# A change to a kernel

A Trainium2 kernel in raw Bass. Each change is traced through the code before it is run; then its result is given, and at the end why.

## The inputs

From the reference program:

~~~python
kernel_name = 'mk_early_fusion_d1_tok_img1024_r4_bdf444'
~~~

The reference program's inputs, by name, type and shape:

~~~text
x: float32 [64, 3, 84, 84]
txt: float32 [64, 77, 256]
L0_tok_pixel_masks: float32 [4, 1, 168, 168]
L0_tok_conv_w: float32 [256, 3, 14, 14]
L0_tok_class_emb: float32 [256]
L0_tok_la_ln_q_g: float32 [256]
L0_tok_la_ln_q_b: float32 [256]
L0_tok_la_wq: float32 [256, 256]
L0_tok_la_ln_kv_g: float32 [256]
L0_tok_la_ln_kv_b: float32 [256]
L0_tok_la_wkv: float32 [256, 512]
L0_tok_la_proj_w: float32 [256, 256]
L0_tok_la_proj_b: float32 [256]
L0_tok_ga_ln_q_g: float32 [256]
L0_tok_ga_ln_q_b: float32 [256]
L0_tok_ga_wq: float32 [256, 256]
L0_tok_ga_ln_kv_g: float32 [256]
L0_tok_ga_ln_kv_b: float32 [256]
L0_tok_ga_wkv: float32 [256, 512]
L0_tok_ga_proj_w: float32 [256, 256]
L0_tok_ga_proj_b: float32 [256]
L0_tok_mod_w: float32 [256, 256]
L0_tok_mod_b: float32 [256]
L0_attn_w_qkv: float32 [768, 256]
L0_attn_b_qkv: float32 [768]
L0_attn_w_out: float32 [256, 256]
L0_attn_b_out: float32 [256]
L0_ffn_w_gate: int32 [768, 256]
L0_ffn_w_up: int32 [768, 256]
L0_ffn_w_down: int32 [256, 768]
~~~

## The kernel

This version passes the check below. Parts that the changes do not touch are left out, as marked.

~~~python
import math
from contextlib import ExitStack
import concourse.bass as bass
from concourse import mybir
F32 = mybir.dt.float32
F32R = mybir.dt.float32r
I32 = mybir.dt.int32
ALU = mybir.AluOpType
ACT = mybir.ActivationFunctionType
AX = mybir.AxisListType
P = 128
C = 256
CK = C // P
B = 64
H8, DH = 8, 32
WIN = 9
NW = 4
RT = B * NW // P
NT = RT * WIN
KP, KN = 118, 5
PATCH = 3 * 14 * 14
KL = PATCH - KP * (KN - 1)
TOK_SCALE = C ** -0.5
LN_EPS = 1e-5
TXT = 77
S = NW + 1 + TXT
T = B * S
NH, HD = 16, 16
HID = 768
HK = HID // P
G = 8
NG = B // G
TG = G * S
HALF = TG // 2
SH = G // 2
ROWS = [0, 128, 256, 384, 512, TG - P]
NR = len(ROWS)
PAIR = 2 * S
SC = NH * S
VD = HD + 1
VS = 32
VW = (NH - 1) * VD + VS
COS_EPS = 1e-7
POWER = -3.2
HALF_PI = 1.5707963267948966
# ... lines 46 to 48 left out
SCALE_Q = 1.0 / 127.0
LN_EXP = "natural_log_exp_and_others"
SIG_ATAN = "sigmoid_and_others"
class Names:
    def __init__(self, nc, stack):
        self.nc, self.stack = nc, stack
    def sb(self, name, *shape, dt=F32):
        return self.stack.enter_context(self.nc.sbuf_tensor(name, [P, *shape], dt))
    def sem(self, name):
        return self.stack.enter_context(self.nc.semaphore(name))
# ... lines 59 to 72 left out
def tokenizer(nc, a, w, ps, h_all):
    with ExitStack() as stack:
        mem = Names(nc, stack)
        sb, sem = mem.sb, mem.sem
# ... lines 77 to 81 left out
        def late(*shape):
            n = math.prod(shape)
            view = patches[:].rearrange("p k n -> p (k n)")[:, used[0]:used[0] + n]
            used[0] += n
            assert used[0] <= KN * NT * P
            names = "abc"[:len(shape)]
            spec = f"p ({' '.join(names)}) -> p {' '.join(names)}"
            return view.rearrange(spec, **dict(zip(names[:-1], shape[:-1])))
# ... lines 90 to 115 left out
        lo = late(RT, C)
# ... lines 117 to 146 left out
        proj_done, lo_ready, lo_tr, lo_T = sem("proj_done"), sem("lo_ready"), sem("lo_tr"), sem("lo_T")
# ... lines 148 to 159 left out
        def cols(bank, c, n):
            return ps[:, bank, c:c + n]
        @block.sync
        def _(sync):
            def patch_load(j):
                c0, c1 = j * WIN * P, (j + 1) * WIN * P
                sync.dma_start(patches[0:KP, 0:KN - 1, c0:c1],
                               a["patches"][0:KP * (KN - 1), c0:c1].rearrange("(k p) n -> p k n", p=KP)
                               ).then_inc(patches_loaded[j], 16)
                sync.dma_start(patches[0:KL, KN - 1, c0:c1], a["patches"][KP * (KN - 1):PATCH, c0:c1]
                               ).then_inc(patches_loaded[j], 16)
            sync.dma_start(conv_w[0:KP, 0:KN - 1, :],
                           a["conv_w"][0:KP * (KN - 1), :].rearrange("(k p) n -> p k n", p=KP)).then_inc(conv_loaded, 16)
            sync.dma_start(conv_w[0:KL, KN - 1, :], a["conv_w"][KP * (KN - 1):PATCH, :]).then_inc(conv_loaded, 16)
            patch_load(0)
            patch_load(1)
            sync.dma_start(h_all[:, NW + 1:S, :], a["txt"]).then_inc(txt_copied, 16)
            sync.wait_ge(patch_ready, RT)
            for j in range(RT):
                for hx in range(2):
                    sync.dma_start(h_all[:, 2 * j + hx, :], patch_out[64 * hx:64 * hx + B, j, :]).then_inc(tok_stored, 16)
            sync.wait_ge(cls_ready, 1)
            sync.dma_start(h_all[:, NW, :], cls_out[0:B, :]).then_inc(tok_stored, 16)
            sync.wait_ge(tok_stored, 16 * (2 * RT + 1))
            sync.wait_ge(txt_copied, 16)
        @block.gpsimd
        def _(pool):
            pool.memset(ones[:], 1.0).then_inc(consts, 1)
            pool.dma_start(w.ident[:], a["ident"]).then_inc(weights_loaded, 16)
            pool.dma_start(pick[:], a["pick"]).then_inc(weights_loaded, 16)
            for dst, src in ((wkv[:], a["la_wkv"]), (wq[:], a["la_wq"]), (gwq[:], a["ga_wq"]), (wproj[:], a["la_proj_w"]),
                             (mod[:], a["mod_w"]), (gwkv[:], a["ga_wkv"]), (gproj[:], a["ga_proj_w"])):
                pool.dma_start(dst, src.rearrange("(k p) n -> p k n", p=P)).then_inc(weights_loaded, 16)
            pool.dma_start(gains[:], a["gains"]).then_inc(weights_loaded, 16)
            pool.dma_start(rows[0:1], a["rows"]).then_inc(weights_loaded, 16)
            pool.dma_start(cls_in[:], a["class_emb"].partition_broadcast(P)).then_inc(weights_loaded, 16)
            for dst, src in ((w.qk[:], a["w_qk"]), (w.v[:], a["w_v"]), (w.out[:], a["w_out"]),
                             (gu_int[:, :, 0:HID], a["w_gate"]), (gu_int[:, :, HID:2 * HID], a["w_up"]),
                             (d_int, a["w_down"])):
                if src is a["w_gate"]:
                    pool.wait_ge(conv_done, NT)
                pool.dma_start(dst, src.rearrange("(k p) n -> p k n", p=P)).then_inc(main_loaded, 16)
            pool.dma_start(w.q_bias[:], a["b_qk"]).then_inc(main_loaded, 16)
            pool.dma_start(w.head_row[:], a["head_row"]).then_inc(main_loaded, 16)
            pool.dma_start(w.head_sum[:], a["head_sum"]).then_inc(main_loaded, 16)
            pool.dma_start(w.v_bias[:], a["b_v"].partition_broadcast(P)).then_inc(main_loaded, 16)
            pool.dma_start(w.out_bias[:], a["b_out"].partition_broadcast(P)).then_inc(main_loaded, 16)
            pool.wait_ge(kv_ready, WIN)
            for j in range(RT):
                t0, t1 = j * WIN, (j + 1) * WIN
                pool.wait_ge(kv_ready, t1)
                pool.wait_ge(q_ready, j + 1)
                pool.wait_ge(tr_done, t1)
                pool.tensor_tensor(hat[:, t0:t1, :], kv[:, t0:t1, 0:C],
                                   q[:, j:j + 1, :].to_broadcast([P, WIN, C]), ALU.mult).then_inc(qk_prod, 1)
            for j in range(RT):
                t0, t1 = j * WIN, (j + 1) * WIN
                pool.wait_ge(p_ready, j + 1)
                pool.tensor_tensor(
                    hat[:, t0:t1, :].rearrange("p n (h d) -> p (n h) d", d=DH),
                    kv[:, t0:t1, C:2 * C].rearrange("p n (h d) -> p n h d", d=DH),
                    s[:, j, :, :].unsqueeze(3).to_broadcast([P, WIN, H8, DH]), ALU.mult).then_inc(pv_prod, 1)
            for j in range(RT):
                pool.wait_ge(gkv_ready, j + 1)
                pool.wait_ge(gq_ready, 1)
                pool.tensor_tensor(gprod[:, j, :], gkv[:, j, 0:C], gq[:], ALU.mult).then_inc(gk_prod, 1)
            for j in range(RT):
                pool.wait_ge(gp_ready, j + 1)
                pool.tensor_tensor(gprod[:, j, :].rearrange("p (h d) -> p h d", d=DH),
                                   gkv[:, j, C:2 * C].rearrange("p (h d) -> p h d", d=DH),
                                   gp[:, j, :].unsqueeze(2).to_broadcast([P, H8, DH]), ALU.mult).then_inc(gv_prod, 1)
        @block.scalar
        def _(act):
            act.preload_act_table_set(LN_EXP)
            act_count = [0]
            def rsqrt(dst, var, got, n, done):
                act.wait_ge(got, n)
                act.activation(dst, var, ACT.Ln, bias=LN_EPS).then_inc(act_step, 1)
                act_count[0] += 1
                act.wait_ge(act_step, act_count[0])
                act.activation(dst, dst, ACT.Exp, scale=-0.5).then_inc(done, 1)
            def evac_pe(t):
                act.wait_ge(conv_done, t + 1)
                act.activation(pe[:, t, :], cols(t % 4, 0, C), ACT.Copy).then_inc(pe_ready, 1)
            def evac_kv(t):
                act.wait_ge(kv_done, t + 1)
                act.activation(kv[:, t, :], cols(6 + t % 2, 0, 2 * C), ACT.Copy).then_inc(kv_ready, 1)
            for t in range(WIN):
                evac_pe(t)
            rsqrt(rstd[:, 0:WIN], mv[:, 0:WIN, 1], mv_ready, 1, rstd_ready)
            rsqrt(rrs[:, 0:1], rmv[:, 0, 1:2], red_mv_ready, 1, red_rstd_ready)
            rsqrt(crs[:], cmv[:, 1:2], cls_mv_ready, 1, cls_rstd_ready)
            for t in range(WIN, NT):
                evac_pe(t)
            rsqrt(rstd[:, WIN:NT], mv[:, WIN:NT, 1], mv_ready, 2, rstd_ready)
            rsqrt(rrs[:, 1:2], rmv[:, 1, 1:2], red_mv_ready, 2, red_rstd_ready)
            for t in range(NT):
                evac_kv(t)
            for j in range(RT):
                act.wait_ge(q_done, j + 1)
                act.activation(q[:, j, :], cols(j, 0, C), ACT.Copy, scale=TOK_SCALE).then_inc(q_ready, 1)
            act.wait_ge(gq_done, 1)
            act.activation(gq[:], cols(2, 0, C), ACT.Copy, scale=TOK_SCALE).then_inc(gq_ready, 1)
            for j in range(RT):
                act.wait_ge(s_ready, j + 1)
                act.activation(s[:, j], s[:, j], ACT.Exp).then_inc(e_ready, 1)
            for j in range(RT):
                rsqrt(lrs[:, j:j + 1], lmv[:, j, 1:2], lo_mv_ready, j + 1, lo_rstd_ready)
            for j in range(RT):
                act.wait_ge(patch_done, j + 1)
                act.activation(patch_out[:, j, :], cols(2 + j, 0, C), ACT.Copy).then_inc(patch_ready, 1)
            for j in range(RT):
                act.wait_ge(gkv_done, j + 1)
                act.activation(gkv[:, j, :], cols(4 + j, 0, 2 * C), ACT.Copy).then_inc(gkv_ready, 1)
            act.wait_ge(gs_T, 1)
            act.activation(gsT[0:H8, :], gsT[0:H8, :], ACT.Exp).then_inc(ge_ready, 1)
        @block.vector
        def _(dve):
            count = [0]
            def link(ins):
                count[0] += 1
                ins.then_inc(dve_step, 1)
                dve.wait_ge(dve_step, count[0])
            def step(ins):
                count[0] += 1
                ins.then_inc(dve_step, 1)
            def stats(st_, mv_, x, done):
                link(dve.bn_stats(st_, x))
                dve.bn_aggr(mv_, st_).then_inc(done, 1)
            def patch_stats(j):
                for t in range(j * WIN, (j + 1) * WIN):
                    dve.wait_ge(pe_ready, t + 1)
                    step(dve.bn_stats(st[:, t, :], pe[:, t, :]))
                dve.wait_ge(dve_step, count[0])
                for t in range(j * WIN, (j + 1) * WIN):
                    last = dve.bn_aggr(mv[:, t, :], st[:, t, :])
                    step(last) if t < (j + 1) * WIN - 1 else last.then_inc(mv_ready, 1)
            def patch_hats(j):
                dve.wait_ge(rstd_ready, j + 1)
                dve.wait_ge(mv_ready, j + 1)
                for t in range(j * WIN, (j + 1) * WIN):
                    dve.tensor_scalar(hat[:, t, :], pe[:, t, :], mv[:, t, 0:1], rstd[:, t:t + 1],
                                      ALU.subtract, ALU.mult).then_inc(hat_done, 1)
            def window_mean(j):
                link(dve.tensor_reduce(red[:, j, :], pe[:, j * WIN:(j + 1) * WIN, :].rearrange("p n c -> p c n"),
                                       AX.X, ALU.add))
                link(dve.tensor_scalar(red[:, j, :], red[:, j, :], 1.0 / WIN, None, ALU.mult))
                stats(rst[:, j, :], rmv[:, j, :], red[:, j, :], red_mv_ready)
            def gained(dst, bank, c0, gb):
                for c in range(CK):
                    ins = dve.tensor_scalar(dst[:, c, :], cols(bank, c0 + c * P, P), gains[:, gb, c:c + 1],
                                            gains[:, gb + 1, c:c + 1], ALU.mult, ALU.add)
                    if c < CK - 1:
                        step(ins)
                return ins
            def kvT_tile(t):
                dve.wait_ge(tr_done, t + 1)
                if t >= 4:
                    dve.wait_ge(kv_done, t - 3)
                gained(kvT[:, t % 4], 4 + t % 2, 0, 2).then_inc(kvT_ready, 1)
# ... lines 320 to 369 left out
            for j in range(RT):
                dve.wait_ge(proj_done, j + 1)
                dve.tensor_tensor(lo[:, j, :], cols(j, 0, C), red[:, j, :], ALU.add).then_inc(lo_ready, 1)
                dve.wait_ge(lo_ready, j + 1)
                stats(lst[:, j, :], lmv[:, j, :], lo[:, j, :], lo_mv_ready)
            for j in range(RT):
# ... lines 376 to 393 left out
            dve.tensor_tensor(gsT[0:H8, :].rearrange("p (w b) -> p w b", b=B),
                              scores.rearrange("p (w b) -> p w b", b=B),
                              gm[0:H8, :].unsqueeze(1).to_broadcast([H8, NW, B]), ALU.subtract).then_inc(gs_T, 1)
            dve.wait_ge(ge_ready, 1)
            link(dve.tensor_reduce(gd[0:H8, :], gsT[0:H8, :].rearrange("p (w b) -> p b w", b=B), AX.X, ALU.add))
# ... lines 399 to 415 left out
        def _(pe_):
# ... lines 417 to 425 left out
            def transposes(bank, c0, src, done):
                for c in range(CK):
                    last = pe_.transpose(cols(bank, c0 + c * P, P), src[:, c * P:(c + 1) * P], w.ident[:])
                last.then_inc(done, 1)
            def tr(t):
                pe_.wait_ge(hat_done, t + 1)
                if t >= 2:
                    pe_.wait_ge(kvT_ready, t - 1)
                transposes(4 + t % 2, 0, hat[:, t, :], tr_done)
            def product(out, lhsT, rhs, done, bias=None, m=P):
                extra = [] if bias is None else bias
                for c in range(CK):
                    last = pe_.matmul(out, lhsT[:, c, :], rhs[:, c, :], start=(c == 0),
                                      stop=(c == CK - 1 and not extra))
                for n, r in enumerate(extra):
                    last = pe_.matmul(out, ones[0:1, 0:m], rows[0:1, r, :], start=False, stop=(n == len(extra) - 1))
                last.then_inc(done, 1)
            def kv_tile(t):
                pe_.wait_ge(kvT_ready, t + 1)
                if t >= 2:
                    pe_.wait_ge(kv_ready, t - 1)
                product(cols(6 + t % 2, 0, 2 * C), kvT[:, t % 4], wkv, kv_done)
# ... lines 448 to 477 left out
            for j in range(RT):
                pe_.wait_ge(lo_ready, j + 1)
                transposes(4 + j, 0, lo[:, j, :], lo_tr)
            pe_.wait_ge(kv_ready, NT)
# ... lines 482 to 498 left out
            last.then_inc(gp_tr, 1)
            pe_.wait_ge(lo_ready, RT)
            pe_.wait_ge(gv_prod, RT)
            for c in range(CK):
# ... lines 503 to 508 left out
def transformer(nc, a, w, ps, h_all, out):
    with ExitStack() as stack:
        mem = Names(nc, stack)
        sb, sem = mem.sb, mem.sem
        h_in = sb("h_in", NR, C)
        h_bias = sb("h_bias", NR, C)
        h2 = sb("h2", NR, C)
# ... lines 516 to 520 left out
        qT, qT_lo = sb("qT", CK, 2, TG, dt=F32R), sb("qT_lo", CK, 2, TG, dt=F32R)
        kT, kT_lo = sb("kT", CK, TG, dt=F32R), sb("kT_lo", CK, TG, dt=F32R)
# ... lines 523 to 530 left out
        mass = sb("key_mass", 2, 2 * NH)
# ... lines 532 to 541 left out
        x1_ready, x2_ready = sem("x1_ready"), sem("x2_ready")
        x1_tr, x2_tr = sem("x1_tr"), sem("x2_tr")
        x1T_ready, x2T_ready = sem("x1T_ready"), sem("x2T_ready")
        v_done, v_ready = sem("v_done"), sem("v_ready")
        qk_done, sq_ready, raw_ready = sem("qk_done"), sem("sq_ready"), sem("raw_ready")
        n2_done, n2_ln, inv_ready = sem("n2_done"), sem("n2_ln"), sem("inv_ready")
        unit_ready, hi_ready, lo_ready = sem("unit_ready"), sem("hi_ready"), sem("lo_ready")
        s_done, clip_ready = sem("s_done"), sem("clip_ready")
        ln_ready, x_ready = sem("ln_ready"), sem("x_ready")
        tanh_ready, atan_ready = sem("tanh_ready"), sem("atan_ready")
        ln_g, a_ready = sem("ln_g"), sem("a_ready")
        mass_ready, rm_ready, vw_ready = sem("mass_ready"), sem("rm_ready"), sem("vw_ready")
        pv_done, outT_ready, out_tr = sem("pv_done"), sem("outT_ready"), sem("out_tr")
# ... lines 555 to 559 left out
        gu_done, sig_ready = sem("gu_done"), sem("sig_ready")
        gate_ready, hid_ready = sem("gate_ready"), sem("hid_ready")
        down_done, y_ready = sem("down_done"), sem("y_ready")
        stored = sem("stored")
        rstd_ln = sem("rstd_ln")
        block = stack.enter_context(nc.Block())
        HV = G // 2
        UNITS = 2 * HK
        JOBS = []
        for s in range(G + 1):
            if s < G:
                JOBS.append(("pv", s, 0, outT_ready, G, s))
                JOBS.append(("out", s, 0, o_ready, G, s))
            if s:
                JOBS.append(("oT", s - 1, 0, oT_ready, G, s - 1))
        JOBS += [("v", k, 1, v_ready, 4, k) for k in range(4)]
        JOBS += [("x1T", n, 2, x1T_ready, 3, n) for n in range(3)]
        JOBS += [("qk", (kind, u), 2, raw_ready if kind == "proj" else n2_ln, 8, u) for kind, u in QK_ORDER]
        JOBS += [("x2T", n, 0, x2T_ready, 3, n) for n in range(3)]
        JOBS += [("gu", (kind, u), 0, gate_ready if kind == "gate" else hid_ready, UNITS, u)
                 for u in range(UNITS) for kind in ("gate", "up")]
        JOBS += [("down", t, 0, y_ready, NR, t) for t in range(NR)]
        assert len(JOBS) % 4 == 0
        NUMBER = {(j[0], j[1]): n for n, j in enumerate(JOBS)}
        def claim(eng, it, before, now, stage, which):
            n = NUMBER[stage, which]
            bank, back, offs = 4 + n % 4, 0, now
            n -= 4
            while True:
                if n < 0:
                    if back:
                        return bank
                    n, back, offs = n + len(JOBS), 1, before
                _, _, off, read, per, i = JOBS[n]
                if off in offs:
                    eng.wait_ge(read, (it + off - back) * per + i + 1)
                    return bank
                n -= 4
        def bank(b, n, rows=P, c=0):
            return ps[0:rows, b, c:c + n]
        def iterate(eng, body):
            every = {0, 1, 2}
            body(-2, set(), {2})
            body(-1, {2}, {1, 2})
            body(0, {1, 2}, every)
            with eng.Fori(1, NG - 2) as it:
                body(it, every, every)
            body(NG - 2, every, {0, 1})
            body(NG - 1, {0, 1}, {0})
        def qk_parts(u, q, k):
            f, hf = UNIT_OF[u]
            cols = slice(hf * HALF, (hf + 1) * HALF)
            if f < CK:
                return q[:, f, :, cols], raw[:, u % 3]
            return k[:, f - CK, cols], raw[:, u % 3, 0]
        @block.sync
        def _(sync):
            rows_in = h_all.rearrange("b s c -> (b s) c")
            rows_out = out.rearrange("b s c -> (b s) c")
            def part(rows, g):
                return rows[g * TG:(g + 1) * TG] if isinstance(g, int) else rows[bass.ds(g * TG, TG)]
            def load(dst, g, done):
                rows = part(rows_in, g)
                sync.dma_start(dst[:, 0:NR - 1, :],
                               rows[0:P * (NR - 1)].rearrange("(t p) c -> p t c", p=P)).then_inc(done, 16)
                sync.dma_start(dst[:, NR - 1, :], rows[TG - P:TG]).then_inc(done, 16)
            def body(it, before, now):
                if 2 in now:
                    if 2 in before:
                        sync.wait_ge(x1_tr, (it + 2) * 3)
                    load(h_in, it + 2, h_loaded)
                if 1 in now:
                    if 0 in now:
                        sync.wait_ge(h2_ready, (it + 1) * NR)
                    load(h_bias, it + 1, hr_loaded)
                if 0 in now:
                    sync.wait_ge(y_ready, (it + 1) * NR)
                    dst = part(rows_out, it)
                    sync.dma_start(dst[0:P * (NR - 1)].rearrange("(t p) c -> p t c", p=P), h2[:, 0:NR - 1, :]
                                   ).then_inc(stored, 16)
                    rest = TG - P * (NR - 1)
                    sync.dma_start(dst[P * (NR - 1):TG], h2[P - rest:P, NR - 1, :]).then_inc(stored, 16)
            iterate(sync, body)
            sync.wait_ge(stored, 32 * NG)
        @block.gpsimd
        def _(pool):
            pool.memset(vw_all[:, :, NH * VD:VW], 0.0).then_inc(pad_ready, 1)
            def scale_values(it, k):
                pool.wait_ge(rm_ready, it * HV + k + 1)
                for s in (2 * k, 2 * k + 1):
                    last = pool.tensor_tensor(vw[0:S, s, :, 0:HD], vw[0:S, s, :, 0:HD],
                                              vw[0:S, s, :, HD:VD].to_broadcast([S, NH, HD]), ALU.mult)
                last.then_inc(vw_ready, 1)
            def difference(g, s):
                pool.wait_ge(ln_ready, g * G + s + 1)
                pool.tensor_tensor(sc[0:S, s, :], lnp[0:S, s % 3, :], sc[0:S, s, :], ALU.subtract).then_inc(x_ready, 1)
            def body(it, before, now):
                if 0 in now:
                    scale_values(it, 0)
                    scale_values(it, 1)
                for s in range(G):
                    if 0 in now and s in (1, 3):
                        scale_values(it, 2 + s // 2)
                    if 1 in now and s:
                        difference(it + 1, s - 1)
                if 1 in now:
                    difference(it + 1, G - 1)
                if 0 in now:
                    pool.wait_ge(hr_loaded, 32 * (it + 1))
                    pool.tensor_tensor(h_bias[:], h_bias[:], w.out_bias[:].unsqueeze(1).to_broadcast([P, NR, C]),
                                       ALU.add).then_inc(hb_ready, 1)
                for u in range(8 if 2 in now else 0):
                    pool.wait_ge(hi_ready, (it + 2) * 8 + u + 1)
                    (lo, x), (hi, _) = qk_parts(u, qT_lo, kT_lo), qk_parts(u, qT, kT)
                    pool.tensor_tensor(lo, x, hi, ALU.subtract).then_inc(lo_ready, 1)
            iterate(pool, body)
        @block.scalar
        def _(act):
            def rstd_order(it, which):
                if isinstance(it, int) and it < 0:
                    return it + 3
                if isinstance(it, int) and it > NG - 3:
                    return NG + it + 1
                return 2 * it + 2 + which
            def rstd(dst, mv, got, g, done, order):
                act.wait_ge(got, g + 1)
                act.activation(dst[:], mv[:, :, 1], ACT.Ln, bias=LN_EPS).then_inc(rstd_ln, 1)
                act.wait_ge(rstd_ln, order)
                act.activation(dst[:], dst[:], ACT.Exp, scale=-0.5).then_inc(done, 1)
            def logs(it, s):
                act.wait_ge(clip_ready, it * 2 * G + 2 * s + 2)
                if s >= 3:
                    act.wait_ge(x_ready, it * G + s - 2)
                act.activation(lnp[0:S, s % 3, :], sc[0:S, s, :], ACT.Ln, bias=1.0)
                act.activation(sc[0:S, s, :], sc[0:S, s, :], ACT.Ln, bias=1.0, scale=-1.0).then_inc(ln_ready, 1)
            def qk_raw(g, u):
                f, hf = UNIT_OF[u]
                b = 4 + NUMBER["qk", ("proj", u)] % 4
                act.wait_ge(qk_done, g * 8 + u + 1)
                if u >= 2:
                    act.wait_ge(n2_done, g * 8 + u - 1)
                act.activation(sq[:, u % 2, :], bank(b, HALF), ACT.Square, bias=w.q_bias[:, f:f + 1]
                               ).then_inc(sq_ready, 1)
                if u >= 3:
                    act.wait_ge(lo_ready, g * 8 + u - 2)
                if f < CK:
                    for e in range(2):
                        last = act.activation(raw[:, u % 3, e, :], bank(b, HALF), ACT.Identity,
                                              bias=w.q_bias_m[:, f, e:e + 1], scale=w.head_row[:, e:e + 1])
                else:
                    last = act.activation(raw[:, u % 3, 0, :], bank(b, HALF), ACT.Identity, bias=w.q_bias[:, f:f + 1])
                last.then_inc(raw_ready, 1)
            def qk_norm(g, u):
                b = 4 + NUMBER["qk", ("norm", u)] % 4
                act.wait_ge(n2_done, g * 8 + u + 1)
                if u >= 3:
                    act.wait_ge(unit_ready, g * 8 + u - 2)
                act.activation(inv[:, u % 3, :], bank(b, HALF), ACT.Ln, bias=N2_BIAS, scale=N2_SCALE
                               ).then_inc(n2_ln, 1)
# ... lines 719 to 721 left out
            def qk_units(g):
                for u in range(8):
                    qk_raw(g, u)
                    if u:
                        qk_norm(g, u - 1)
                qk_norm(g, 7)
            def two(k):
                return sc[0:S, 2 * k:2 * k + 2, :]
            def angle_steps(it):
                for k in range(HV):
                    act.wait_ge(x_ready, it * G + 2 * k + 2)
                    act.activation(two(k), two(k), ACT.Tanh, scale=0.25).then_inc(tanh_ready, 1)
                    yield
                for k in range(HV):
                    act.wait_ge(tanh_ready, it * HV + k + 1)
                    act.activation(two(k), two(k), ACT.Arctan).then_inc(atan_ready, 1)
                    yield
            def sigmoid(g, u):
                b = 4 + NUMBER["gu", ("gate", u)] % 4
                act.wait_ge(gu_done, g * UNITS + u + 1)
                if u >= 2:
                    act.wait_ge(gate_ready, g * UNITS + u - 1)
                act.activation(sig[:, u % 2, :], bank(b, HALF), ACT.Sigmoid).then_inc(sig_ready, 1)
            def power(it, k, exp):
                if not exp:
                    act.wait_ge(atan_ready, it * HV + k + 1)
                    act.activation(two(k), two(k), ACT.Ln, bias=1.0 + HALF_PI, scale=-2.0).then_inc(ln_g, 1)
                else:
                    act.wait_ge(ln_g, it * HV + k + 1)
                    act.activation(two(k), two(k), ACT.Exp, scale=POWER).then_inc(a_ready, 1)
            def out_turned(it, s):
                act.wait_ge(o_tr, it * G + s + 1)
                act.activation(oT[:, :, s * S:(s + 1) * S],
                               bank(4 + NUMBER["oT", s] % 4, CK * S).rearrange("p (c n) -> p c n", c=CK), ACT.Copy
                               ).then_inc(oT_ready, 1)
            def weighted_out(it, s):
                act.wait_ge(pv_done, it * G + s + 1)
                act.activation(outT[:, s % 2, :], bank(4 + NUMBER["pv", s] % 4, NH * S // 4), ACT.Copy
                               ).then_inc(outT_ready, 1)
            def body(it, before, now):
                if now == {2}:
                    act.preload_act_table_set(LN_EXP)
                for s in range(G):
                    if 0 in now:
                        weighted_out(it, s)
                    if s == 4 and 2 in now:
                        rstd(rstd1, mv1, mv1_ready, it + 2, rstd1_ready, rstd_order(it, 1))
                    if 1 in now and s:
                        logs(it + 1, s - 1)
                    if 0 in now and s:
                        out_turned(it, s - 1)
                if 1 in now:
                    logs(it + 1, G - 1)
                if 0 in now:
                    out_turned(it, G - 1)
                    rstd(rstd2, mv2, mv2_ready, it, rstd2_ready, rstd_order(it, 2))
                if 2 in now:
                    qk_units(it + 2)
                if now != {2}:
                    act.preload_act_table_set(SIG_ATAN)
                angles = angle_steps(it + 1) if 1 in now else iter(())
                next(angles, None)
                for u in range(UNITS if 0 in now else 0):
                    sigmoid(it, u)
                    if u % 3 < 2:
                        next(angles, None)
                for _ in angles:
                    pass
                if 1 in now:
                    act.preload_act_table_set(LN_EXP)
                    for k in range(HV):
                        power(it + 1, k, False)
                        if k:
                            power(it + 1, k - 1, True)
                    power(it + 1, HV - 1, True)
            iterate(act, body)
        @block.vector
        def _(dve):
            def moments(h, mv, done):
                for t in range(NR):
                    last = dve.bn_stats(stats[:, t, :], h[:, t, :])
                dve.drain()
                for t in range(NR):
                    last = dve.bn_aggr(mv[:, t, :], stats[:, t, :])
                last.then_inc(done, 1)
            def moments1(g):
                dve.wait_ge(h_loaded, 32 * (g + 1))
                moments(h_in, mv1, mv1_ready)
            def moments2(g):
                dve.wait_ge(h2_ready, NR * (g + 1))
                moments(h2, mv2, mv2_ready)
            def normalise(x, h, mv, rs, mv_got, rs_got, g, done):
                dve.wait_ge(mv_got, g + 1)
                dve.wait_ge(rs_got, g + 1)
                for t in range(NR):
                    dve.tensor_scalar(x[:, t, :], h[:, t, :], mv[:, t, 0:1], rs[:, t:t + 1],
                                      ALU.subtract, ALU.mult).then_inc(done, 1)
            def turned(xT, stage, tr, ready, g):
                for n in range(3):
                    b = 4 + NUMBER[stage, n] % 4
                    dve.wait_ge(tr, g * 3 + n + 1)
                    if n < CK:
                        dve.tensor_copy(xT[:, n, 0:4 * P], bank(b, 4 * P)).then_inc(ready, 1)
                    else:
                        tail = bank(b, 4 * P).rearrange("p (c n) -> p c n", c=CK)
                        rest = TG - 5 * P
                        dve.tensor_copy(xT[:, :, 4 * P:5 * P], tail[:, :, 0:P])
                        dve.tensor_copy(xT[:, :, 5 * P:TG], tail[:, :, 2 * P - rest:2 * P]).then_inc(ready, 1)
            def values(it, k):
                b = 4 + NUMBER["v", k] % 4
# ... lines 832 to 837 left out
            def clip(g, s, q):
                dve.wait_ge(s_done, g * 2 * G + 2 * s + q + 1)
                dve.tensor_scalar(sc[0:S, s, 4 * PAIR * q:4 * PAIR * (q + 1)].rearrange("p (b n) -> p b n", b=2),
                                  ps[0:S, 2 * q:2 * q + 2, 0:2 * PAIR], -1.0 + COS_EPS, 1.0 - COS_EPS,
                                  ALU.max, ALU.min).then_inc(clip_ready, 1)
            def qk_unit(g, u):
                dve.wait_ge(inv_ready, g * 8 + u + 1)
                dve.wait_ge(raw_ready, g * 8 + u + 1)
                for e in range(2 if UNIT_OF[u][0] < CK else 1):
                    last = dve.scalar_tensor_tensor(out=raw[:, u % 3, e, :], in0=inv[:, u % 3, :], scalar=1e12,
                                                    in1=raw[:, u % 3, e, :], op0=ALU.min, op1=ALU.mult)
                last.then_inc(unit_ready, 1)
            def qk_high(g, u):
                dve.wait_ge(unit_ready, g * 8 + u + 1)
                dve.tensor_copy(*qk_parts(u, qT, kT)).then_inc(hi_ready, 1)
            def mlp_unit(g, u):
                j, hf = u // 2, u % 2
                dve.wait_ge(sig_ready, g * UNITS + u + 1)
                dve.tensor_tensor(act_gate[:, u % 2, :], bank(4 + NUMBER["gu", ("gate", u)] % 4, HALF),
                                  sig[:, u % 2, :], ALU.mult).then_inc(gate_ready, 1)
                dve.wait_ge(gate_ready, g * UNITS + u + 1)
                dve.tensor_tensor(hid[:, j, hf * HALF:(hf + 1) * HALF],
                                  bank(4 + NUMBER["gu", ("up", u)] % 4, HALF), act_gate[:, u % 2, :], ALU.mult
                                  ).then_inc(hid_ready, 1)
            def result(g, t):
                dve.wait_ge(down_done, g * NR + t + 1)
                dve.tensor_tensor(h2[:, t, :], bank(4 + NUMBER["down", t] % 4, C), h2[:, t, :], ALU.add
                                  ).then_inc(y_ready, 1)
            def key_mass(it, k):
                dve.wait_ge(a_ready, it * HV + k + 1)
                dve.wait_ge(v_ready, it * 4 + k + 1)
                dve.tensor_reduce(mass[0:S, k % 2, :], sc[0:S, 2 * k:2 * k + 2, :].rearrange("p s (h q) -> p (s h) q", q=S),
                                  AX.X, ALU.add).then_inc(mass_ready, 1)
                dve.wait_ge(mass_ready, it * HV + k + 1)
                dve.reciprocal(vw[0:S, 2 * k:2 * k + 2, :, HD], mass[0:S, k % 2, :].rearrange("p (s h) -> p s h", h=NH)
                               ).then_inc(rm_ready, 1)
# ... lines 874 to 885 left out
            def residual(it, t, before):
                dve.wait_ge(op_done, it * NR + t + 1)
                if t == 0:
                    dve.wait_ge(hb_ready, it + 1)
                    if 0 in before:
                        dve.wait_ge(stored, 32 * it)
                dve.tensor_tensor(h2[:, t, :], bank(t % 4, C), h_bias[:, t, :], ALU.add).then_inc(h2_ready, 1)
            def body(it, before, now):
                out_, score, proj = 0 in now, 1 in now, 2 in now
                if out_:
                    key_mass(it, 0)
                    key_mass(it, 1)
                if proj:
                    if not out_:
                        moments1(it + 2)
                for s in range(G):
                    if score:
                        clip(it + 1, s, 0)
                    if out_:
                        head_out(it, s)
                    if score:
                        clip(it + 1, s, 1)
                    if out_ and s in (0, 2):
                        key_mass(it, 2 + s // 2)
                    if proj and out_ and s == 3:
                        moments1(it + 2)
                    if proj and s == 6:
                        normalise(x1, h_in, mv1, rstd1, mv1_ready, rstd1_ready, it + 2, x1_ready)
                if out_:
                    for t in range(NR):
                        residual(it, t, before)
                    moments2(it)
                if score:
                    for k in range(4):
                        values(it + 1, k)
                if proj:
                    turned(x1T, "x1T", x1_tr, x1T_ready, it + 2)
                if out_:
                    normalise(x2, h2, mv2, rstd2, mv2_ready, rstd2_ready, it, x2_ready)
                if proj:
                    for u in range(8):
                        qk_unit(it + 2, u)
                        if u:
                            qk_high(it + 2, u - 1)
                    qk_high(it + 2, 7)
                if out_:
                    turned(x2T, "x2T", x2_tr, x2T_ready, it)
                    for u in range(UNITS):
                        mlp_unit(it, u)
                    for t in range(NR):
                        result(it, t)
            iterate(dve, body)
        @block.tensor
        def _(pe):
            def values(it, k, before, now):
                b = claim(pe, it, before, now, "v", k)
                if k == 0:
# ... lines 943 to 947 left out
                                         start=(c == 0), stop=(c == CK - 1))
                last.then_inc(v_done, 1)
            def scores(it, s, q, before):
                g = it + 1
                if s == 0 and q == 0:
                    pe.wait_ge(hi_ready, 8 * (g + 1))
                    pe.wait_ge(lo_ready, 8 * (g + 1))
                    if 0 in before:
                        pe.wait_ge(h2_ready, it * NR)
                if s:
                    pe.wait_ge(clip_ready, g * 2 * G + 2 * (s - 1) + q + 1)
                at = slice(s * S, (s + 1) * S)
                for r in (2 * q, 2 * q + 1):
                    rows = slice(32 * r, 32 * r + 32)
                    for c in range(CK):
                        for n, (k_, q_) in enumerate(((kT, qT), (kT, qT_lo), (kT_lo, qT))):
                            last = pe.matmul(bank(r, PAIR, S, c * PAIR), k_[rows, c, at], q_[rows, c, :, at],
                                             start=(n == 0), stop=(n == 2))
                last.then_inc(s_done, 1)
            def turn(it, x, ready, stage, tr, g, before, now):
                for n in range(3):
                    b = claim(pe, it, before, now, stage, n)
                    if n == 0:
                        pe.wait_ge(ready, g * NR + 4)
                    if n == 2:
                        pe.wait_ge(ready, g * NR + NR)
                    parts = [(t, n) for t in range(4)] if n < CK else [(t, c) for c in range(CK) for t in (4, 5)]
                    for i, (t, c) in enumerate(parts):
                        last = pe.transpose(bank(b, P, P, i * P), x[:, t, c * P:(c + 1) * P], w.ident[:])
                    last.then_inc(tr, 1)
# ... lines 978 to 992 left out
            def gate_up(it, u, before, now):
                j, hf = u // 2, u % 2
                if u == 0:
                    pe.wait_ge(x2T_ready, 3 * (it + 1))
                for i, kind in enumerate(("gate", "up")):
                    b = claim(pe, it, before, now, "gu", (kind, u))
                    for c in range(CK):
                        last = pe.matmul(bank(b, HALF), w.gu[:, c, i * HID + j * P:i * HID + (j + 1) * P],
                                         x2T[:, c, hf * HALF:(hf + 1) * HALF], start=(c == 0), stop=(c == CK - 1))
                last.then_inc(gu_done, 1)
            def down(it, t, before, now):
                b = claim(pe, it, before, now, "down", t)
                if t == 0:
                    pe.wait_ge(hid_ready, UNITS * (it + 1))
                for k in range(HK):
                    last = pe.matmul(bank(b, C), hid[:, k, ROWS[t]:ROWS[t] + P], w.d[:, k, :],
                                     start=(k == 0), stop=(k == HK - 1))
                last.then_inc(down_done, 1)
            def weighted(it, s, before, now):
                b = claim(pe, it, before, now, "pv", s)
                if s == 0 and isinstance(it, int) and it == 0:
                    pe.wait_ge(pad_ready, 1)
                if s % 2 == 0:
                    pe.wait_ge(vw_ready, it * HV + s // 2 + 1)
                for h in range(NH):
                    i = h % 4
                    last = pe.matmul(ps[VS * i:VS * (i + 1), b, (h // 4) * S:(h // 4 + 1) * S],
                                     vw_all[0:S, s, h * VD:h * VD + VS], sc[0:S, s, h * S:(h + 1) * S],
                                     start=True, stop=True)
                last.then_inc(pv_done, 1)
            def turn_back(it, s, before, now):
                b = claim(pe, it, before, now, "out", s)
                pe.wait_ge(outT_ready, it * G + s + 1)
                for n in range(NH // 4):
                    last = pe.transpose(bank(b, P, S, n * P), outT[:, s % 2, n * S:(n + 1) * S], w.ident[:])
                last.then_inc(out_tr, 1)
            def turn_o(it, s, before, now):
                b = claim(pe, it, before, now, "oT", s)
                pe.wait_ge(o_ready, it * G + s + 1)
                for c in range(CK):
                    last = pe.transpose(bank(b, S, P, c * S), o[0:S, s % 2, c * P:(c + 1) * P],
                                        w.ident[0:S, 0:S])
                last.then_inc(o_tr, 1)
# ... lines 1036 to 1040 left out
                    pe.wait_ge(clip_ready, (it + 2) * 2 * G)
                for c in range(CK):
                    last = pe.matmul(bank(t % 4, C), oT[:, c, ROWS[t]:ROWS[t] + P], w.out[:, c, :],
                                     start=(c == 0), stop=(c == CK - 1))
                last.then_inc(op_done, 1)
            def body(it, before, now):
                for s in range(G):
                    if 0 in now:
                        weighted(it, s, before, now)
                    if 1 in now:
                        scores(it, s, 0, before)
                    if 0 in now:
                        turn_back(it, s, before, now)
                        if s:
                            turn_o(it, s - 1, before, now)
                    if 1 in now:
                        scores(it, s, 1, before)
                if 0 in now:
                    turn_o(it, G - 1, before, now)
                    for t in range(NR):
                        project(it, t, now)
                if 1 in now:
                    for k in range(4):
                        values(it, k, before, now)
                if 2 in now:
                    turn(it, x1, x1_ready, "x1T", x1_tr, it + 2, before, now)
                    qk(it, before, now)
                if 0 in now:
                    turn(it, x2, x2_ready, "x2T", x2_tr, it, before, now)
                    for u in range(UNITS):
                        gate_up(it, u, before, now)
                    for t in range(NR):
                        down(it, t, before, now)
            iterate(pe, body)
UNIT_OF = [(f, hf) for f in range(2 * CK) for hf in range(2)]
QK_ORDER = [("proj", 0)] + [x for u in range(1, 8) for x in (("proj", u), ("norm", u - 1))] + [("norm", 7)]
def program(nc, a, out):
    h_all = nc.dram_tensor("tokens", [B, S, C], F32).ap()
    with ExitStack() as stack:
        mem = Names(nc, stack)
        w = Weights(mem)
        ps = stack.enter_context(nc.psum_tensor("ps", [P, 8, 512], F32))
        tokenizer(nc, a, w, ps, h_all)
        transformer(nc, a, w, ps, h_all, out)
def kernel(**inputs):
# ... lines 1086 to 1093 left out
    data = {
# ... lines 1095 to 1102 left out
        "pick": np.tile(np.eye(B, dtype=np.float32), (2, 1)),
        "head_sum": np.kron(np.eye(P // HD, dtype=np.float32), np.ones((HD, HD), np.float32)),
        "head_row": np.repeat(np.tile(np.eye(2, dtype=np.float32), (P // HD // 2, 1)), HD, axis=0),
# ... lines 1106 to 1113 left out
    for n, v in data.items():
        v = np.ascontiguousarray(v)
        arrays["in_" + n] = v
        aps[n] = nc.dram_tensor("in_" + n, v.shape, mybir.dt.from_np(v.dtype), kind="ExternalInput").ap()
    out = nc.dram_tensor("out", [B, S, C], F32, kind="ExternalOutput").ap()
# ... lines 1119 to 1122 left out
~~~

## The check

Each version is built for the chip and then run in the instruction-level simulator with its race detector on. The run must end, and the outputs must be finite and agree with the reference within bounds. A version can fail by a data race, a semaphore race, a deadlock, NaN or inf, wrong values, a read of memory that it has not written, or a refusal by the build. The simulator fills memory that was never written with NaN and refuses most reads of bytes that still belong to an earlier tile. The race detector takes semaphore waits and drains, with what follows from them, as order. Queue order serves between TensorE's matmuls and transposes, except in the row-tile case below; on another engine it does not order a compute instruction's write after an earlier compute instruction's read, whatever the distance. It also counts as data races, when nothing orders them, two engines on one PSUM bank and 32-partition quadrant, reads included; two matmuls from different row tiles of one tiling mode into one bank and quadrant; and two Pool instructions in which different Q7 cores both read or both write the same 16 partitions, the cores being counted from each operand's start partition. A wait on an engine's compute instruction covers its earlier compute instructions. Most reads of SBUF or PSUM bytes last written under another tensor's name are refused, padding included.

## Change 1, to the kernel above

~~~diff
--- before.py
+++ after.py
@@ -545,7 +545,8 @@
         v_done, v_ready = sem("v_done"), sem("v_ready")
         qk_done, sq_ready, raw_ready = sem("qk_done"), sem("sq_ready"), sem("raw_ready")
         n2_done, n2_ln, inv_ready = sem("n2_done"), sem("n2_ln"), sem("inv_ready")
-        unit_ready, hi_ready, lo_ready = sem("unit_ready"), sem("hi_ready"), sem("lo_ready")
+        unit_ready, hi_ready = sem("unit_ready"), sem("hi_ready")
+        q_lo_ready, k_lo_ready = sem("q_lo_ready"), sem("k_lo_ready")
         s_done, clip_ready = sem("s_done"), sem("clip_ready")
         ln_ready, x_ready = sem("ln_ready"), sem("x_ready")
         tanh_ready, atan_ready = sem("tanh_ready"), sem("atan_ready")
@@ -565,20 +566,21 @@
         block = stack.enter_context(nc.Block())
         HV = G // 2
         UNITS = 2 * HK
+        DOWN_AT = {-1: (0, 1), 0: (2,), 1: (3,), 2: (4,), 3: (5,)}
         JOBS = []
-        for s in range(G + 1):
-            if s < G:
+        for s in range(-1, G + 1):
+            if 0 <= s < G:
                 JOBS.append(("pv", s, 0, outT_ready, G, s))
                 JOBS.append(("out", s, 0, o_ready, G, s))
-            if s:
+            if s > 0:
                 JOBS.append(("oT", s - 1, 0, oT_ready, G, s - 1))
+            JOBS += [("down", t, -1, y_ready, NR, t) for t in DOWN_AT.get(s, ())]
         JOBS += [("v", k, 1, v_ready, 4, k) for k in range(4)]
         JOBS += [("x1T", n, 2, x1T_ready, 3, n) for n in range(3)]
         JOBS += [("qk", (kind, u), 2, raw_ready if kind == "proj" else n2_ln, 8, u) for kind, u in QK_ORDER]
         JOBS += [("x2T", n, 0, x2T_ready, 3, n) for n in range(3)]
         JOBS += [("gu", (kind, u), 0, gate_ready if kind == "gate" else hid_ready, UNITS, u)
                  for u in range(UNITS) for kind in ("gate", "up")]
-        JOBS += [("down", t, 0, y_ready, NR, t) for t in range(NR)]
         assert len(JOBS) % 4 == 0
         NUMBER = {(j[0], j[1]): n for n, j in enumerate(JOBS)}
         def claim(eng, it, before, now, stage, which):
@@ -598,14 +600,15 @@
         def bank(b, n, rows=P, c=0):
             return ps[0:rows, b, c:c + n]
         def iterate(eng, body):
-            every = {0, 1, 2}
+            every = {-1, 0, 1, 2}
             body(-2, set(), {2})
             body(-1, {2}, {1, 2})
-            body(0, {1, 2}, every)
+            body(0, {1, 2}, {0, 1, 2})
             with eng.Fori(1, NG - 2) as it:
                 body(it, every, every)
-            body(NG - 2, every, {0, 1})
-            body(NG - 1, {0, 1}, {0})
+            body(NG - 2, every, {-1, 0, 1})
+            body(NG - 1, {-1, 0, 1}, {-1, 0})
+            body(NG, {-1, 0}, {-1})
         def qk_parts(u, q, k):
             f, hf = UNIT_OF[u]
             cols = slice(hf * HALF, (hf + 1) * HALF)
@@ -628,17 +631,17 @@
                     if 2 in before:
                         sync.wait_ge(x1_tr, (it + 2) * 3)
                     load(h_in, it + 2, h_loaded)
+                if -1 in now:
+                    sync.wait_ge(y_ready, it * NR)
+                    dst = part(rows_out, it - 1)
+                    sync.dma_start(dst[0:P * (NR - 1)].rearrange("(t p) c -> p t c", p=P), h2[:, 0:NR - 1, :]
+                                   ).then_inc(stored, 16)
+                    rest = TG - P * (NR - 1)
+                    sync.dma_start(dst[P * (NR - 1):TG], h2[P - rest:P, NR - 1, :]).then_inc(stored, 16)
                 if 1 in now:
                     if 0 in now:
                         sync.wait_ge(h2_ready, (it + 1) * NR)
                     load(h_bias, it + 1, hr_loaded)
-                if 0 in now:
-                    sync.wait_ge(y_ready, (it + 1) * NR)
-                    dst = part(rows_out, it)
-                    sync.dma_start(dst[0:P * (NR - 1)].rearrange("(t p) c -> p t c", p=P), h2[:, 0:NR - 1, :]
-                                   ).then_inc(stored, 16)
-                    rest = TG - P * (NR - 1)
-                    sync.dma_start(dst[P * (NR - 1):TG], h2[P - rest:P, NR - 1, :]).then_inc(stored, 16)
             iterate(sync, body)
             sync.wait_ge(stored, 32 * NG)
         @block.gpsimd
@@ -668,10 +671,10 @@
                     pool.wait_ge(hr_loaded, 32 * (it + 1))
                     pool.tensor_tensor(h_bias[:], h_bias[:], w.out_bias[:].unsqueeze(1).to_broadcast([P, NR, C]),
                                        ALU.add).then_inc(hb_ready, 1)
-                for u in range(8 if 2 in now else 0):
+                for u in range(4, 8 if 2 in now else 0):
                     pool.wait_ge(hi_ready, (it + 2) * 8 + u + 1)
                     (lo, x), (hi, _) = qk_parts(u, qT_lo, kT_lo), qk_parts(u, qT, kT)
-                    pool.tensor_tensor(lo, x, hi, ALU.subtract).then_inc(lo_ready, 1)
+                    pool.tensor_tensor(lo, x, hi, ALU.subtract).then_inc(k_lo_ready, 1)
             iterate(pool, body)
         @block.scalar
         def _(act):
@@ -701,7 +704,7 @@
                 act.activation(sq[:, u % 2, :], bank(b, HALF), ACT.Square, bias=w.q_bias[:, f:f + 1]
                                ).then_inc(sq_ready, 1)
                 if u >= 3:
-                    act.wait_ge(lo_ready, g * 8 + u - 2)
+                    act.wait_ge(q_lo_ready if u < 7 else k_lo_ready, g * 4 + (u - 3) % 4 + 1)
                 if f < CK:
                     for e in range(2):
                         last = act.activation(raw[:, u % 3, e, :], bank(b, HALF), ACT.Identity,
@@ -777,7 +780,7 @@
                     rstd(rstd2, mv2, mv2_ready, it, rstd2_ready, rstd_order(it, 2))
                 if 2 in now:
                     qk_units(it + 2)
-                if now != {2}:
+                if now & {0, 1}:
                     act.preload_act_table_set(SIG_ATAN)
                 angles = angle_steps(it + 1) if 1 in now else iter(())
                 next(angles, None)
@@ -850,6 +853,10 @@
             def qk_high(g, u):
                 dve.wait_ge(unit_ready, g * 8 + u + 1)
                 dve.tensor_copy(*qk_parts(u, qT, kT)).then_inc(hi_ready, 1)
+            def q_low(g, u):
+                dve.wait_ge(hi_ready, g * 8 + u + 1)
+                (lo, x), (hi, _) = qk_parts(u, qT_lo, kT_lo), qk_parts(u, qT, kT)
+                dve.tensor_tensor(lo, x, hi, ALU.subtract).then_inc(q_lo_ready, 1)
             def mlp_unit(g, u):
                 j, hf = u // 2, u % 2
                 dve.wait_ge(sig_ready, g * UNITS + u + 1)
@@ -892,9 +899,12 @@
                 dve.tensor_tensor(h2[:, t, :], bank(t % 4, C), h_bias[:, t, :], ALU.add).then_inc(h2_ready, 1)
             def body(it, before, now):
                 out_, score, proj = 0 in now, 1 in now, 2 in now
-                if out_:
-                    key_mass(it, 0)
-                    key_mass(it, 1)
+                down = -1 in now
+                for k, t in enumerate(DOWN_AT[-1]):
+                    if down:
+                        result(it - 1, t)
+                    if out_:
+                        key_mass(it, k)
                 if proj:
                     if not out_:
                         moments1(it + 2)
@@ -907,6 +917,8 @@
                         clip(it + 1, s, 1)
                     if out_ and s in (0, 2):
                         key_mass(it, 2 + s // 2)
+                    for t in DOWN_AT.get(s, ()) if down else ():
+                        result(it - 1, t)
                     if proj and out_ and s == 3:
                         moments1(it + 2)
                     if proj and s == 6:
@@ -924,6 +936,8 @@
                     normalise(x2, h2, mv2, rstd2, mv2_ready, rstd2_ready, it, x2_ready)
                 if proj:
                     for u in range(8):
+                        if 2 <= u < 6:
+                            q_low(it + 2, u - 2)
                         qk_unit(it + 2, u)
                         if u:
                             qk_high(it + 2, u - 1)
@@ -932,8 +946,6 @@
                     turned(x2T, "x2T", x2_tr, x2T_ready, it)
                     for u in range(UNITS):
                         mlp_unit(it, u)
-                    for t in range(NR):
-                        result(it, t)
             iterate(dve, body)
         @block.tensor
         def _(pe):
@@ -951,7 +963,8 @@
                 g = it + 1
                 if s == 0 and q == 0:
                     pe.wait_ge(hi_ready, 8 * (g + 1))
-                    pe.wait_ge(lo_ready, 8 * (g + 1))
+                    pe.wait_ge(q_lo_ready, 4 * (g + 1))
+                    pe.wait_ge(k_lo_ready, 4 * (g + 1))
                     if 0 in before:
                         pe.wait_ge(h2_ready, it * NR)
                 if s:
@@ -1003,7 +1016,7 @@
             def down(it, t, before, now):
                 b = claim(pe, it, before, now, "down", t)
                 if t == 0:
-                    pe.wait_ge(hid_ready, UNITS * (it + 1))
+                    pe.wait_ge(hid_ready, UNITS * it)
                 for k in range(HK):
                     last = pe.matmul(bank(b, C), hid[:, k, ROWS[t]:ROWS[t] + P], w.d[:, k, :],
                                      start=(k == 0), stop=(k == HK - 1))
@@ -1044,17 +1057,19 @@
                                      start=(c == 0), stop=(c == CK - 1))
                 last.then_inc(op_done, 1)
             def body(it, before, now):
-                for s in range(G):
-                    if 0 in now:
+                for s in range(-1, G):
+                    if s >= 0 and 0 in now:
                         weighted(it, s, before, now)
-                    if 1 in now:
+                    if s >= 0 and 1 in now:
                         scores(it, s, 0, before)
-                    if 0 in now:
+                    if s >= 0 and 0 in now:
                         turn_back(it, s, before, now)
                         if s:
                             turn_o(it, s - 1, before, now)
-                    if 1 in now:
+                    if s >= 0 and 1 in now:
                         scores(it, s, 1, before)
+                    for t in DOWN_AT.get(s, ()) if -1 in now else ():
+                        down(it, t, before, now)
                 if 0 in now:
                     turn_o(it, G - 1, before, now)
                     for t in range(NR):
@@ -1069,8 +1084,6 @@
                     turn(it, x2, x2_ready, "x2T", x2_tr, it, before, now)
                     for u in range(UNITS):
                         gate_up(it, u, before, now)
-                    for t in range(NR):
-                        down(it, t, before, now)
             iterate(pe, body)
 UNIT_OF = [(f, hf) for f in range(2 * CK) for hf in range(2)]
 QK_ORDER = [("proj", 0)] + [x for u in range(1, 8) for x in (("proj", u), ("norm", u - 1))] + [("norm", 7)]
~~~

### Trace

1. Hunks, in order.
 - Semaphore `lo_ready` of `transformer` becomes `q_lo_ready` and `k_lo_ready`.
 - `DOWN_AT` is added, and `JOBS` moves the six "down" jobs to the front with offset -1.
 - `iterate` gains stage -1 and a trip `body(NG, ...)`.
 - Sync stores `h2` for it-1, ahead of the `h_bias` load.
 - Pool subtracts only u=4..7. ACT's wait in `qk_raw` changes, and so does the preload condition.
 - DVE gains `q_low`, and `result(it - 1, t)` moves in among `key_mass`, `clip` and `head_out`.
 - PE: `scores` waits on both new semaphores, `down` waits for `UNITS * it`, and `down` moves into the s loop.

2. Does the job table match PE's issue order? New numbers: down0=0, down1=1, pv0=2, out0=3, down2=4, pv1=5, out1=6, oT0=7, down3=8, pv2=9, out2=10, oT1=11, down4=12, pv3=13, out3=14, oT2=15, down5=16, pv4=17, and so on to oT7=29. Then v 30-33, x1T 34-36, qk 37-52, x2T 53-55 and gu 56-79. The total is 80, divisible by 4. PE's body issues down 0 and 1 at s=-1, then per s: weighted, turn_back, turn_o(s-1), down. That is the same order.

3. Are the claims right in a middle trip? down0 (bank 4) wraps to job 76, gate u=10, and waits `gate_ready` >= (it-1)*12+11. down1 takes job 77 through `hid_ready`. pv0 and out0 take 78 and 79. down2 takes job 0 and waits `y_ready` >= (it-1)*6+1, which is `result(it-1, 0)`. pv1 (bank 5) takes job 1 the same way. down3, down4 and down5 chain on bank 4, and pv5=20 takes job 16, `y_ready` for t=5. Every reuse waits for the previous reader, so no PE write meets a DVE or ACT read on one bank.

4. The first loop trip passes `before = every` although `body(0)` had no stage -1. Could a claim reach a down job of the trip before? Only jobs 0-3 wrap, and they stop at 76-79, offset 0, which `body(0)` ran. No such wait is formed. In `body(0)`, jobs 0, 1, 4, 8, 12 and 16 are skipped: pv1 walks 1, 77, ..., 49 (norm5) and waits `n2_ln` >= 14; pv5 reaches 52, norm7, and waits for 16. Both are the last real users. `body(-1)`: v0 reaches 50 and waits `raw_ready` >= 8.

5. Last trips, NG=8. In `body(7)`, x2T0 (53) skips the qk and v jobs to 29, oT7, and gu's job 56 reaches 28. In `body(8)`, down0 waits `gate_ready` >= 95, and down2 waits `y_ready` >= 43. DVE runs results 42..47. Sync waits `y_ready` >= 48 and stores group 7; `stored` reaches 32*8. Pool's `range(4, 0)` is empty. ACT issues nothing, because `now & {0, 1}` is empty. Every engine has its trip.

6. Can the engines block one another in the s loop? DVE runs result 0, key_mass 0, result 1, key_mass 1, clip(0,0), head_out 0, clip(0,1), key_mass 2, result 2. PE runs down0, down1, pv0 (needs key_mass 0, then Pool's scaling), scores(0,0), out0, scores(0,1), down2. down2 needs only result 0 and the unconditional scores before it. At s=1, down3 needs result 2, which DVE reaches before clip(1,0). down4 needs result 3, down5 result 4 and pv5 result 5, each at least a DVE step earlier. oT1 on bank 7 needs ACT's `out_turned(0)`, which follows logs(0), needing only clips of s=0. pv6 needs `out_turned(3)`; ACT's rstd before it needs moments1, which DVE reaches after result 5. No cycle.

7. `h2`: may `residual(it)` overwrite values not yet stored? It waits `stored` >= 32*it when 0 is in `before`. The it-th store is issued in the same trip, after `y_ready` >= it*6. Had the `h_bias` load stayed first, its wait for `h2_ready` >= (it+1)*6 would have blocked that store. The patch puts the store first, so it can proceed. `result(it-1)` writes after `normalise` read `h2`: DVE's later waits on `x2_tr` lie between, and PE's transposes there needed `x2_ready`. Closed.

8. `hid`: `mlp_unit(it)` writes while `down(it-1)` may still read? DVE has passed `down_done` for result(it-1, 5) earlier in the trip, which covers all six groups. The read itself waits `hid_ready` >= 12*it, the full count after `mlp_unit(it-1, 11)`.

9. Removing the end-of-trip `result` removes a DVE wait on `down_done`. What else leaned on it? `clip` waits `s_done`, issued after `weighted` of that s, so `sc` is safe. `x2T` is covered by `sig_ready`, behind `gu_done`. `sig` slot 0 is next written after `gu_done` of the new group, which needs `x2T_ready`, after DVE's earlier multiplies.

10. `q_low`: u=0..3 are the q units (f<2). At u=2, DVE runs q_low(0), after high(0) in the previous turn, and waits `hi_ready` >= g*8+1. Operands are `raw` fp32, `qT` and `qT_lo`, all SBUF from partition 0, shape [P, 2, HALF]; the Trainium skill lists two-SBUF-input adds as ordinary VectorE work and asks for a shared start quadrant, which holds.

11. ACT's slot wait: u=3,4,5,6 take `q_lo_ready` g*4+1..4; u=7 takes `k_lo_ready` g*4+1, Pool's u=4. Each is the reader of slot u%3. Blocking? ACT runs raw2, norm1, raw3. q_low(0) needs unit1 before it, so norm1, already issued. raw6 needs q_low(3), after unit4, so norm4, which precedes raw6. raw7 needs Pool's u=4, after unit5 and high4, with norm5 before raw7. Closed.

12. Next group: slots of u=0..2 have no wait of their own. PE's scores wait both semaphores to 4*(g+1) before the qk matmuls of g+1, and ACT waits `qk_done`. `qT_lo` written by DVE while PE reads it for it+1? DVE's clip(it+1, 7, 1) waits the last `s_done` first. Each new semaphore has one incrementing engine.

13. The hidden bodies of `head_out`, `project`, `qk_norm` and `values`, and PE's unprinted `qk`, are not judged. `it - 1` as a loop expression resembles the existing `it + off - back`.

14. Forecast: no fault follows from the printed lines. The riskiest new access is `residual` over `h2` against the delayed store, closed by `dve.wait_ge(stored, 32 * it)` with the store now ahead of the `h_bias` load. A pass is expected.

Verdict before the run: it passes the check (chance of passing: 89 in 100).

### Result

The version passed the check.

## Why change 1 passed

A near version deadlocked:

~~~text
DeadlockException: Deadlock detected!
simulate(): machine quiescent with 29 timeline(s) still parked — deadlock:
  core 0 I-1202: parked on SemWait { wait: SyncWait { sync_type: semaphore, id: 190, ant_name: Some("q_lo_ready"), wait_mode: sem_ge_imm, wait_value: Some(1), wait_reg: None }, receive_overhead_ns: 8 }
  core 0 I-2205: parked on SemWait { wait: SyncWait { sync_type: semaphore, id: 187, ant_name: Some("inv_ready"), wait_mode: sem_ge_imm, wait_value: Some(3), wait_reg: None }, receive_overhead_ns: 11 }
[cut]
~~~

From that version to this one:

~~~diff
--- before.py
+++ after.py
@@ -937,9 +937,9 @@
                 if proj:
                     for u in range(8):
+                        if 2 <= u < 6:
+                            q_low(it + 2, u - 2)
                         qk_unit(it + 2, u)
                         if u:
                             qk_high(it + 2, u - 1)
-                        if 2 <= u < 6:
-                            q_low(it + 2, u - 2)
                     qk_high(it + 2, 7)
                 if out_:
~~~

The place most easily broken is the order of `q_low` against `qk_unit` on DVE. ACT issues raw2, norm1, raw3, norm2. In `qk_raw`, raw3 now waits `q_lo_ready` for `g * 4 + 1`, which `q_low(0)` supplies. `qk_unit(2)` waits `inv_ready` for `g * 8 + 3`, which has to come from norm2, behind raw3; the line of `qk_norm` that raises `inv_ready` is left out.

Here `q_low(it + 2, u - 2)` stands before `qk_unit(it + 2, u)`. `q_low(0)` then needs only `qk_high(0)`, done in the turn u=1 after `qk_unit(1)`, so norm1, which ACT issues before raw3. The last case is alike: raw6 needs `q_low(3)`, issued after `qk_unit(4)`, so norm4, which ACT issues before raw6.

The near version put `q_low` after `qk_unit(u)`. DVE then sat at `qk_unit(2)` and ACT at raw3. The message shows both: `q_lo_ready` with `wait_value: Some(1)` and `inv_ready` with `wait_value: Some(3)`, the values for g=0. It names no engines; the values fit these two waits.

The rule comes from the code: each engine passes its waits in program order, so an increment that one engine awaits must not lie behind a wait that the first engine must satisfy later. The kernel before the change took all eight subtractions on Pool, off DVE's queue.

On a chip. No chip run of this version is shown, and a pass in the simulator leaves that open.

The trace in hindsight. Step 11 decided it: it traced "raw2, norm1, raw3" against `q_low(0)` and closed the cycle that stopped the near version. Step 14 ranks `h2` as riskiest; the near version broke at step 11's place.

Step 1 is false in "to the front": only down0 and down1 are there; down2 to down5 take numbers 4, 8, 12 and 16, as step 2 lists.

Step 6 is false in "needs only result 0 and the unconditional scores": `scores` at s=0 waits `hi_ready`, `q_lo_ready`, `k_lo_ready` and, with 0 in `before`, `h2_ready`; out0 also waits `outT_ready`. Those are fed without down2, so its conclusion stands.

Step 10's "`raw` fp32" rests on a left-out declaration, step 11 partly on the left-out end of `qk_norm`. The pass settles the doubts of step 13 in the simulator.

To carry over. When work moves onto an in-order engine that also waits on the consumer of its result, list both engines' waits in order for the first reuse of the rotating buffer, and check that the release is issued before the wait that depends on the next fill.
